# A change to a kernel

A Trainium2 kernel in Tile for eight cores. Each change is traced through the code before it is run; then its result is given, and at the end why.

## The inputs

From the reference program:

~~~python
kernel_name = 'mk_conv_seq_d1_conv_nchw64_c0af1e'
_drawn_inputs = setup_float32
def setup_float32(seed: int = 0):
    np.random.seed(seed)
    _w = jnp.asarray
    def _rec_inputs():
        import jax
        import jax.numpy as jnp
        _gk = jax.random.key(0)
        x = -0.000125 + 0.9999 * jax.random.normal(jax.random.fold_in(_gk, 1), (2, 64, 512, 512), jnp.float32)
        return x
    x = _rec_inputs()
    def _L0_conv_setup():
        import jax, jax.numpy as jnp
        import numpy as np
        from jax import lax
        _REC_LO = np.array([0.23037781330885523, 0.7148465705525415, 0.6308807679295904, -0.02798376941698385, -0.18703481171888114, 0.030841381835986965, 0.032883011666982945, -0.010597401784997278], dtype=np.float32)
        _DEC_LO = _REC_LO[::-1].copy()
        _DEC_HI = (_REC_LO * np.array([-1.0, 1.0] * 4, dtype=np.float32)).copy()
        _FLEN = 8
        _K = 0.1
        _LN_EPS = 1e-05
        def _dwt_last(x):
            pad = [(0, 0)] * (x.ndim - 1) + [(_FLEN - 1, _FLEN - 1)]
            xe = jnp.pad(x, pad, mode='symmetric')[..., 1:]
            L = xe.shape[-1]
            lhs = xe.reshape(-1, 1, L)
            rhs = jnp.stack([jnp.asarray(_DEC_LO[::-1]), jnp.asarray(_DEC_HI[::-1])])[:, None, :]
            y = lax.conv_general_dilated(lhs, rhs, window_strides=(2,), padding='VALID')
            y = y.reshape(x.shape[:-1] + (2, y.shape[-1]))
            return (y[..., 0, :], y[..., 1, :])
        def _dwt_axis(x, axis):
            x = jnp.swapaxes(x, axis, -1)
            a, d = _dwt_last(x)
            return (jnp.swapaxes(a, axis, -1), jnp.swapaxes(d, axis, -1))
        key = jax.random.key(0)
        k1, k2, k3 = jax.random.split(key, 3)
        B, C, H, W = (2, 64, 512, 512)
        x = jax.random.normal(k1, (B, C, H, W), dtype=jnp.float32)
        conv_w = jax.random.normal(k2, (C, C), dtype=jnp.float32) * (1.0 / np.sqrt(C))
        conv_b = jax.random.normal(k3, (C,), dtype=jnp.float32) * 0.01
        ln_w = jnp.ones((C,), dtype=jnp.float32)
        ln_b = jnp.zeros((C,), dtype=jnp.float32)
        return {'x': x, 'conv_w': conv_w, 'conv_b': conv_b, 'ln_w': ln_w, 'ln_b': ln_b}
    _L0_conv_all = _L0_conv_setup()
    _L0_conv_in = {k: v for k, v in _L0_conv_all.items() if k in ('conv_w', 'conv_b', 'ln_w', 'ln_b', )}
    del _L0_conv_all
    return {
        "x": x,
        "L0_conv_conv_w": _L0_conv_in["conv_w"],
        "L0_conv_conv_b": _L0_conv_in["conv_b"],
        "L0_conv_ln_w": _L0_conv_in["ln_w"],
        "L0_conv_ln_b": _L0_conv_in["ln_b"],
    }
def setup_float32(seed=0):
    import zlib
    import numpy as np
    out = dict(_drawn_inputs(seed))
    spreads = {'L0_conv_ln_w': (1.0, 0.2), 'L0_conv_ln_b': (0.0, 0.1)}
    factors = {'L0_conv_conv_b': 5.937}
    for name, (base, spread) in spreads.items():
        noise = np.random.default_rng([zlib.crc32(name.encode()), seed]).standard_normal(out[name].shape)
        drawn = base * np.exp(spread * noise) if base else spread * noise
        out[name] = jnp.asarray(drawn.astype(out[name].dtype))
    for name, factor in factors.items():
        out[name] = (out[name] * factor).astype(out[name].dtype)
    return out
def setup_inputs():
    return {k: jnp.asarray(v).astype(jnp.bfloat16) for k, v in setup_float32(0).items()}
~~~

## The kernel

This version passes the check below. Lines that stand in the diff are not repeated here, as marked.

~~~python
import numpy as np
import ml_dtypes
from concourse import mybir, bass
from concourse.libnrt import get_dma_mask_from_physical, logical_to_physical_core_id, PhysicalAddress
BF = mybir.dt.bfloat16
F32 = mybir.dt.float32
A = mybir.AluOpType
AF = mybir.ActivationFunctionType
NPBF = ml_dtypes.bfloat16
NU = 9
NR = 2 * NU
SETS = 2
ORD = [1, 4, 2, 6, 5, 3, 7]
NW = 259
REC_LO = np.array([0.23037781330885523, 0.7148465705525415, 0.6308807679295904, -0.02798376941698385,
                   -0.18703481171888114, 0.030841381835986965, 0.032883011666982945, -0.010597401784997278], np.float32)
DEC_HI = REC_LO * np.array([-1.0, 1.0] * 4, np.float32)
FLO = REC_LO
FHI = DEC_HI[::-1].copy()
def input_shard_spec():
    return {}
def _dwt_matrix(filt):
    m = np.zeros((512, NW), np.float32)
    for i in range(NW):
        for t in range(8):
            r = 2 * i - 6 + t
            if r < 0:
                r = -1 - r
            if r > 511:
                r = 1023 - r
            m[r, i] += filt[t]
    return m
def _resize_matrix():
    m = np.zeros((NW, 512), np.float32)
    for h in range(512):
        y = (h + 0.5) * NW / 512 - 0.5
        f = int(np.floor(y))
        t = y - f
        m[min(max(f, 0), NW - 1), h] += 1 - t
        m[min(max(f + 1, 0), NW - 1), h] += t
    return m
GT = [(0, 6), (6, 5), (11, 5)]
PERM = [1, 0] + list(range(2, NU))
COMBO = [(0, 0), (0, 1)] + [(1, j) for j in range(4)] + [(2, j) for j in range(2, 6)] + [(3, j) for j in range(4, 8)] + [(4, 6), (4, 7)]
def _unit_tables(n):
    lo, hi, res = _dwt_matrix(FLO), _dwt_matrix(FHI), _resize_matrix()
    r0 = 16 * (n % 32)
    xs = min(max(r0 - 8, 0), 480)
    hs = int(np.floor((r0 + 0.5) * NW / 512 - 0.5))
    ma = np.zeros((4, 32, 4, 2, 10), np.float32)
    for q in range(10):
        i = hs + q
        if not 0 <= i < NW:
            continue
        for f, m in enumerate((lo, hi)):
            col = m[:, i]
            assert np.abs(col[xs:xs + 32]).sum() >= np.abs(col).sum() * 0.9999
            for cc in range(4):
                ma[cc, :, cc, f, q] = col[xs:xs + 32]
    co = np.zeros((64, 2, 16, 2), np.float32)
    tot = np.zeros(16)
    for ci, (p, j) in enumerate(COMBO):
        for hh in range(2):
            i = hs + 2 * p + hh
            if not 0 <= i < NW:
                continue
            for h in range(2):
                co[:, hh, ci, h] = res[i, r0 + 2 * j + h]
                tot[2 * j + h] += res[i, r0 + 2 * j + h]
    assert np.allclose(tot, 1.0, atol=1e-5)
    return ma.reshape(128, 80), co.reshape(128, 32), (n // 32, xs, r0)
def _tables():
    tma = np.zeros((8, 128, NU, 80), np.float32)
    tco = np.zeros((8, 128, NU, 32), np.float32)
    tof = np.zeros((8, NU * 3), np.int32)
    cache = {}
    for pid in range(8):
        for u in range(NU):
            n = 63 if pid == 0 else (pid - 1) * NU + PERM[u]
            if n not in cache:
                cache[n] = _unit_tables(n)
            ma, co, of = cache[n]
            tma[pid, :, u] = ma
            tco[pid, :, u] = co
            tof[pid, 3 * u:3 * u + 3] = of
    return tma.reshape(8, 128, NU * 80), tco.reshape(8, 128, NU * 32), tof
def _band_w():
    lo, hi = _dwt_matrix(FLO), _dwt_matrix(FHI)
    wb = np.zeros((128, 2, 4, 2, 67), np.float32)
    for k in range(4):
        for w in range(128):
            l = lo[128 * k + w, 64 * k:64 * k + 67]
            g = hi[128 * k + w, 64 * k:64 * k + 67]
            wb[w, 0, k, 0], wb[w, 0, k, 1] = g, -g
            wb[w, 1, k, 0], wb[w, 1, k, 1] = l, l
    return wb
CH = [(0, 128), (128, 128), (256, 3)]
def _band_r():
    res = _resize_matrix()
    rw = np.zeros((128, 3, 512), np.float32)
    rng = []
    for a, (s, n) in enumerate(CH):
        rw[:n, a] = res[s:s + n]
# ... lines 104 to 109 stand in the diff
    x = ins["x"]
    pid = nc.partition_id()
    g = nc.gpsimd
    tma, tco, tof = _tables()
    rw, rng = _band_r()
    d_ma = nc.inline_tensor(tma.astype(NPBF), name="d_ma")
    d_co = nc.inline_tensor(tco.astype(NPBF), name="d_co")
    d_of = nc.inline_tensor(tof, name="d_of")
    d_wb = nc.inline_tensor(_band_w().reshape(128, -1).astype(NPBF), name="d_wb")
    d_rw = nc.inline_tensor(rw.reshape(128, -1).astype(NPBF), name="d_rw")
    selv = np.zeros((2, 64, 8, 8, 2), np.float32)
    for j in range(8):
        for h in range(2):
            selv[h, :, j, j, h] = 1.0 / 64
    d_sv = nc.inline_tensor(selv.reshape(128, 128).astype(NPBF), name="d_sv")
    lo2, hi2 = rng[2]
    NX = hi2 - lo2
    r3 = np.broadcast_to(rw[0:3, 2, lo2:hi2].T[None], (128, NX, 3)).reshape(128, NX * 3)
    d_r3 = nc.inline_tensor(np.ascontiguousarray(r3).astype(NPBF), name="d_r3")
    rsd = nc.dram_tensor("rsd", [NU, 8, 2, 512], BF, kind="Internal")
    cen = np.eye(64, dtype=np.float32) - 1.0 / 64
    d_ce = nc.inline_tensor(np.concatenate([cen, cen], 1).astype(NPBF), name="d_ce")
    arr = [[tc.alloc_semaphore(f"arr{s}_{r}") for r in range(1, 8)] for s in range(SETS)]
    credit = [[tc.alloc_semaphore(f"cr{s}_{r}") for r in range(1, 8)] for s in range(SETS)]
    got = [tc.alloc_semaphore(f"got{s}") for s in range(SETS)]
    NST = 4
    sent = [tc.alloc_semaphore(f"sent{j}") for j in range(NST)]
    from contextlib import ExitStack
    with ExitStack() as es:
        pool = es.enter_context(tc.sbuf_pool(name="sbuf", bufs=1))
        pxw = es.enter_context(tc.sbuf_pool(name="pxw", bufs=4))
        pxm = es.enter_context(tc.sbuf_pool(name="pxm", bufs=4))
        p2 = es.enter_context(tc.sbuf_pool(name="p2", bufs=2))
        p1 = es.enter_context(tc.sbuf_pool(name="p1", bufs=1))
        py = es.enter_context(tc.sbuf_pool(name="py", bufs=4))
        psa = es.enter_context(tc.psum_pool(name="psa", bufs=2))
        psu = es.enter_context(tc.psum_pool(name="psu", bufs=2))
        pse = es.enter_context(tc.psum_pool(name="pse", bufs=1))
        psb = es.enter_context(tc.psum_pool(name="psb", bufs=2))
        psv = es.enter_context(tc.psum_pool(name="psv", bufs=1))
        recv = [[pool.tile([128, 4, 512], BF, name=f"recv{s}_{r}") for r in range(1, 8)] for s in range(SETS)]
        stg = [pool.tile([128, 4, 512], BF, name=f"stg{j}") for j in range(NST)]
        ma = pool.tile([128, NU, 80], BF, name="ma")
        co = pool.tile([128, NU, 32], BF, name="co")
        of = pool.tile([1, NU * 3], mybir.dt.int32, name="of")
        wb = pool.tile([128, 2, 4, 2, 67], BF, name="wb")
        rwt = pool.tile([128, 2, 512], BF, name="rwt")
        sv = pool.tile([128, 8, 16], BF, name="sv")
        rt3 = pool.tile([128, NX, 3], BF, name="rt3")
        lnwh = pool.tile([128, 1], BF, name="lnwh")
        lnw = pool.tile([128, 1], F32, name="lnw")
        ce = pool.tile([64, 128], BF, name="ce")
        w64 = pool.tile([64, 64], BF, name="w64")
        wd1 = pool.tile([64, 64, 2], BF, name="wd1")
        wd2 = pool.tile([64, 2, 64], BF, name="wd2")
        cb = pool.tile([64, 1], BF, name="cb")
        w2 = pool.tile([128, 64], BF, name="w2")
        bd = pool.tile([128, 128], BF, name="bd")
        bc = pool.tile([128, 1], F32, name="bc")
        lnbh = pool.tile([128, 1], BF, name="lnbh")
        lnb = pool.tile([128, 1], F32, name="lnb")
        one = pool.tile([128, 1], F32, name="one")
        epst = pool.tile([128, 1], F32, name="epst")
        def setup_dma():
            q = nc.scalar
            q.dma_start(out=wb[:], in_=d_wb[:, :])
            q.dma_start(out=w64[:], in_=ins["L0_conv_conv_w"][:, :])
            q.dma_start(out=ce[:], in_=d_ce[:, :])
            q.dma_start(out=cb[:], in_=ins["L0_conv_conv_b"].rearrange("(c a) -> c a", a=1))
            q.dma_start(out=co[:], in_=d_co[bass.ds(pid, 1), :, :].rearrange("a p f -> (a p) f"))
            q.dma_start(out=rt3[:], in_=d_r3[:, :])
            q.dma_start(out=rwt[:], in_=d_rw[:, 0:1024])
            q.dma_start(out=sv[:], in_=d_sv[:, :])
            for h in range(2):
                q.dma_start(out=lnbh[64 * h:64 * h + 64], in_=ins["L0_conv_ln_b"].rearrange("(c a) -> c a", a=1))
                q.dma_start(out=lnwh[64 * h:64 * h + 64], in_=ins["L0_conv_ln_w"].rearrange("(c a) -> c a", a=1))
        def setup():
            nc.vector.memset(one[:], 1.0 + 1e-6)
            nc.vector.memset(epst[:], 1e-5)
            nc.vector.memset(bd[:], 0.0)
            for h in range(2):
                nc.vector.tensor_copy(wd1[:, :, h], w64[:])
                nc.vector.tensor_copy(wd2[:, h, :], w64[:])
            pw = psa.tile([128, 512], F32, name="pw", tag="a")
            nc.tensor.matmul(pw[:, 0:64], lhsT=wd1[:], rhs=ce[:, 0:64], start=True, stop=True)
            nc.vector.tensor_copy(w2[:], pw[:, 0:64])
            pw2 = psa.tile([128, 512], F32, name="pw2", tag="a")
            nc.tensor.matmul(pw2[:, 0:64], lhsT=wd2[:], rhs=ce[:, 0:64], start=True, stop=True)
            nc.vector.tensor_copy(bd[0:64, 0:64], pw2[0:64, 0:64])
            nc.vector.tensor_copy(bd[64:128, 64:128], pw2[64:128, 0:64])
            pw3 = psa.tile([128, 512], F32, name="pw3", tag="a")
            nc.tensor.matmul(pw3[:, 0:1], lhsT=ce[:], rhs=cb[:], start=True, stop=True)
            nc.vector.tensor_copy(bc[:], pw3[:, 0:1])
# ... lines 203 to 264 stand in the diff
                            lhs = P[:, k, 5 * f + p]
                            if k > 0 and f == 0:
                                nc.tensor.matmul(puv[:, :, 64 * k:64 * k + 3], lhsT=lhs, rhs=wb[:, f, k, :, 0:3], start=False, stop=False)
                                nc.tensor.matmul(puv[:, :, 64 * k + 3:64 * k + cols], lhsT=lhs, rhs=wb[:, f, k, :, 3:cols], start=False, stop=False)
                            else:
# ... lines 270 to 384 stand in the diff
            v = out.rearrange("b o (j two) w -> b two o j w", two=2)
            for two in range(2):
                nc.sync.dma_start(out=v[b, two, :, h0:h0 + 4, :], in_=t[64 * two:64 * two + 64])
        with tc.If(pid == 0) as cmp:
            def sig(rd, k):
                s = rd % SETS
                g.remote_sem_update_broadcast(credit[s][k], None, replica_group_size=8, release=[recv[s][k][:]])
# ... lines 392 to 417 stand in the diff
                    with tc.tile_critical(done={(got[s], 1): [recv[s][k]]}):
                        nc.sync.clobber_nop([nc.sync.lower_ap(recv[s][k][:])])
                        nc.sync.wait_ge(arr[s][k], 8 * (rd // SETS + 1)).then_inc(got[s], 1)
                    outd(k * NU + PERM[rd // 2], rd % 2, recv[s][k])
                    if i + D < len(seq):
                        sig(*seq[i + D])
        with cmp.Else():
            def off(u, t):
# ... lines 426 to 437 stand in the diff
                        for arm in g.switch_core_id(n=128):
                            me = arm.logical % 8
                            tgt = PhysicalAddress.from_phys(logical_to_physical_core_id(arm.logical - me))
                            if me == 0:
                                g.wait_ge(credit[s][0], 0)
                                continue
                            g.wait_ge(credit[s][me - 1], 2 * (rd // SETS + 1))
# ... lines 445 to 479 stand in the diff
                    g.wait_ge(credit[s][k], 2 * ((NR - s + SETS - 1) // SETS))
~~~

## The check

Each version is built for the chip and then run in the instruction-level simulator with its race detector on. The run must end, and the outputs must be finite and agree with the reference within bounds. A version can fail by a data race, a semaphore race, a deadlock, NaN or inf, wrong values, a read of memory that it has not written, or a refusal by the build. The simulator fills memory that was never written with NaN and refuses most reads of bytes that still belong to an earlier tile. Tile gives a tile its slot at its first write; tiles of one tag take their slots in the order in which the code first writes them, while other ready work may be reordered; a deadlock over slots is found when the kernel is built.

## Change 1, to the kernel above

~~~diff
--- before.py
+++ after.py
@@ -104,6 +104,56 @@
         nz = np.nonzero(np.abs(res[s:s + n]).sum(0))[0]
         rng.append((int(nz[0]), int(nz[-1]) + 1))
     return rw, rng
+PE, ACT, DVE, POOL, SP = "PE", "ACT", "DVE", "POOL", "SP"
+RES = {"xw": 4, "xm": 4, "G": 2, "a": 2, "P": 2, "u": 2, "e": 1, "s": 2, "q": 2, "T": 2, "b": 2, "v": 1,
+       "y": 4, "y2": 4, "R": 1, "st": 4}
+class Op:
+    pass
+class Sched:
+    def __init__(self):
+        self.ops = []
+        self.su = []
+    def op(self, u, eng, dur, fn, deps=(), lat=0.0, acq=(), rel=()):
+        o = Op()
+        o.u, o.fn, o.deps, o.lat, o.acq, o.rel = u, fn, list(deps), lat, acq, rel
+        o.eng = eng if isinstance(eng, dict) else {eng: dur}
+        o.flex = isinstance(eng, dict)
+        o.idx = len(self.ops)
+        o.done = None
+        self.ops.append(o)
+        return o
+    def emit(self):
+        free = dict.fromkeys((PE, ACT, DVE, POOL, SP), 0.0)
+        res = {k: [0.0] * n for k, n in RES.items()}
+        todo = list(self.ops)
+        order = []
+        while todo:
+            best = {}
+            for o in todo:
+                if o.u > todo[0].u + 4:
+                    break
+                if any(d.done is None for d in o.deps) or any(not res[r] for r in o.acq):
+                    continue
+                t0 = max([d.done + (0.15 if d.by != PE or PE not in o.eng else 0.0) for d in o.deps] + [min(res[r]) + 0.1 for r in o.acq] + [0.0])
+                for e, dur in o.eng.items():
+                    t = max(t0, free[e])
+                    key = (round(t, 2), o.u, o.idx)
+                    if e not in best or key < best[e][0]:
+                        best[e] = (key, o, t, dur)
+            e = min(best, key=lambda e: (best[e][2], best[e][2] + best[e][3]))
+            _, o, t, dur = best[e]
+            for r in o.acq:
+                res[r].remove(min(res[r]))
+            o.by = e
+            free[e] = t + dur
+            o.done = t + dur + o.lat
+            for r in o.rel:
+                res[r].append(o.done)
+            todo.remove(o)
+            order.append((t, len(order), o, e))
+        order.sort(key=lambda v: v[:2])
+        for _, _, o, e in order:
+            o.fn(e) if o.flex else o.fn()
 def kernel(tc, ins, outs):
     nc = tc.nc
     out = outs[0]
@@ -203,62 +253,83 @@
         def setup_late():
             nc.vector.tensor_copy(lnb[:], lnbh[:])
             nc.vector.tensor_copy(lnw[:], lnwh[:])
-        def load_w(b, xs, qs):
-            xw = []
-            for g0, gn in GT:
-                tl = pxw.tile([128, 6, 512], BF, name="xw")
-                src = x.rearrange("b (g cc) h w -> b cc h g w", cc=4)[bass.ds(b, 1), :, bass.ds(xs, 32), g0:g0 + gn, :]
-                for cc in range(4):
-                    qs[cc % len(qs)].dma_start(out=tl[32 * cc:32 * cc + 32, 0:gn], in_=src[0, cc])
-                xw.append(tl)
-            return xw
-        def load_m(b, r0):
-            xm = []
-            for hf in range(2):
-                tl = pxm.tile([128, 4, 512], BF, name="xm")
-                src = x[bass.ds(b, 1), :, bass.ds(r0 + 8 * hf, 8), :].rearrange("b c (j two) w -> b two c j w", two=2)
-                for h in range(2):
-                    nc.sync.dma_start(out=tl[64 * h:64 * h + 64], in_=src[0, h])
-                xm.append(tl)
-            return xm
+        def dma_w(tl, t, b, xs, qs):
+            g0, gn = GT[t]
+            src = x.rearrange("b (g cc) h w -> b cc h g w", cc=4)[bass.ds(b, 1), :, bass.ds(xs, 32), g0:g0 + gn, :]
+            for cc in range(4):
+                qs[cc % len(qs)].dma_start(out=tl[32 * cc:32 * cc + 32, 0:gn], in_=src[0, cc])
+        def dma_m(tl, hf, b, r0):
+            src = x[bass.ds(b, 1), :, bass.ds(r0 + 8 * hf, 8), :].rearrange("b c (j two) w -> b two c j w", two=2)
+            for h in range(2):
+                nc.sync.dma_start(out=tl[64 * h:64 * h + 64], in_=src[0, h])
+        def evac(e, o, i):
+            if e == ACT:
+                nc.scalar.activation(o, i, AF.Copy)
+            else:
+                nc.vector.tensor_copy(o, i)
         def build_g(u):
             G = p2.tile([128, 32, 64], BF, name="G")
             g.tensor_tensor(out=G[:], in0=w2[:, None, :].broadcast_to([128, 32, 64]),
                             in1=co[:, u, :, None].broadcast_to([128, 32, 64]), op=A.mult)
             return G
+        R50 = float(np.sqrt(50.0))
         class Unit:
-            def __init__(self, u, xw, emit):
-                self.u, self.xw, self.emit = u, xw, emit
-            def stage_a(self):
-                u, xw = self.u, self.xw
-                P = p2.tile([128, 4, 10, 64, 2], BF, name="P")
-                self.P = P
-                ei = 0
-                for t, (g0, gn) in enumerate(GT):
-                    for k in range(4):
+            pass
+        def unit_ops(sch, u, emit, load_w1, load_m, first=False, pre=None, late=None):
+            U = Unit()
+            U.xw, U.xm, U.ys, U.y2, U.st = {}, {}, {}, {}, {}
+            op = sch.op
+            ein = {ACT: 0.43, DVE: 0.55}
+            def l_w(t):
+                U.xw[t] = pxw.tile([128, 6, 512], BF, name="xw")
+                load_w1(U.xw[t], t)
+            lw = [op(u, SP, 0.9 if first else 1.85, lambda t=t: l_w(t), lat=2.8, acq=["xw"]) for t in range(3)]
+            if pre:
+                sch.su = [op(u, DVE, 2.0, pre, deps=lw, lat=0.5)]
+            su = sch.su
+            if late:
+                op(u, DVE, 0.2, late, deps=su, lat=0.5)
+            def l_m(hf):
+                U.xm[hf] = pxm.tile([128, 4, 512], BF, name="xm")
+                load_m(U.xm[hf], hf)
+            lm = [op(u, SP, 1.25, lambda hf=hf: l_m(hf), lat=3.0, acq=["xm"]) for hf in range(2)]
+            def mk_g():
+                U.G = build_g(u)
+            og = op(u, POOL, 4.5, mk_g, deps=su, acq=["G"])
+            ae, ams, cms, dms = [], [], [], []
+            for t, (g0, gn) in enumerate(GT):
+                for k in range(4):
+                    h = {}
+                    def a_mm(t=t, k=k, gn=gn, h=h):
+                        if t == 0 and k == 0:
+                            U.P = p2.tile([128, 4, 10, 64, 2], BF, name="P")
                         pa = psa.tile([128, 512], F32, name="pa", tag="a")
+                        h["pa"] = pa
                         for gi in range(gn):
-                            nc.tensor.matmul(pa[:, 80 * gi:80 * gi + 80], lhsT=xw[t][:, gi, 128 * k:128 * k + 128],
+                            nc.tensor.matmul(pa[:, 80 * gi:80 * gi + 80], lhsT=U.xw[t][:, gi, 128 * k:128 * k + 128],
                                              rhs=ma[:, u, :], start=True, stop=True)
-                        o = P[:, k, :, 4 * g0:4 * (g0 + gn), :].rearrange("w f c h -> w c f h")
-                        i = pa[:, 0:80 * gn].rearrange("w (c f h) -> w c f h", f=10, h=2)
-                        if ei % 2 == 0:
-                            nc.scalar.activation(o, i, AF.Copy)
-                        else:
-                            nc.vector.tensor_copy(o, i)
-                        ei += 1
-                        yield
-            def stage_b(self):
-                P = self.P
-                s = p2.tile([128, 5, 256], BF, name="s")
-                sR = p2.tile([128, 5, NX], BF, name="sR")
-                self.s, self.sR = s, sR
-                pe = pse.tile([128, 512], F32, name="pe", tag="e")
-                pev = pe[:, 0:30].rearrange("m (p s w) -> m p s w", p=5, s=2)
-                R50 = float(np.sqrt(50.0))
-                for p in range(5):
-                    pu = psu.tile([128, 512], F32, name="pu", tag="u")
-                    puv = pu[:].rearrange("m (s w) -> m s w", s=2)
+                    m = op(u, PE, 0.055 * gn, a_mm, deps=[lw[t]] + ams[-1:], acq=["a"] + (["P"] if t == 0 and k == 0 else []),
+                           rel=["xw"] if k == 3 else [])
+                    ams.append(m)
+                    def a_ev(e, k=k, g0=g0, gn=gn, h=h):
+                        o = U.P[:, k, :, 4 * g0:4 * (g0 + gn), :].rearrange("w f c h -> w c f h")
+                        i = h["pa"][:, 0:80 * gn].rearrange("w (c f h) -> w c f h", f=10, h=2)
+                        evac(e, o, i)
+                    ae.append(op(u, ein, None, a_ev, deps=[m], rel=["a"]))
+            bms, mult = [], []
+            for p in range(5):
+                n = 256 if p < 4 else 271
+                h = {}
+                def b_mm(p=p, h=h):
+                    P = U.P
+                    if p == 0:
+                        U.s = p2.tile([128, 5, 256], BF, name="s")
+                        U.sR = p2.tile([128, 5, NX], BF, name="sR")
+                        pe = pse.tile([128, 512], F32, name="pe", tag="e")
+                        U.pev = pe[:, 0:30].rearrange("m (p s w) -> m p s w", p=5, s=2)
+                    pt = psu.tile([128, 512], F32, name="pu", tag="u")
+                    puv = pt[:].rearrange("m (s w) -> m s w", s=2)
+                    h["puv"] = puv
                     for k in range(4):
                         cols = 67 if k < 3 else 64
                         for f in range(2):
@@ -270,115 +341,128 @@
                                 nc.tensor.matmul(puv[:, :, 64 * k:64 * k + cols], lhsT=lhs, rhs=wb[:, f, k, :, 0:cols],
                                                  start=(k == 0 and f == 0), stop=(k == 3 and f == 1))
                             if k == 3:
-                                nc.tensor.matmul(pev[:, p], lhsT=lhs, rhs=wb[:, f, k, :, 64:67], start=(f == 0), stop=(f == 1))
-                    n = 256 if p < 4 else 271
-                    sq = p2.tile([128, 2, 272], BF, name="sq")
-                    q = p2.tile([128, 272], BF, name="q")
-                    ln = p2.tile([128, 272], F32, name="ln")
-                    nc.scalar.activation(sq[:, :, 0:256], puv, AF.Square, scale=R50)
+                                nc.tensor.matmul(U.pev[:, p], lhsT=lhs, rhs=wb[:, f, k, :, 64:67], start=(f == 0), stop=(f == 1))
+                bm = op(u, PE, 0.85, b_mm, deps=ae + bms[-1:] + su, acq=["u"] + (["s", "e"] if p == 0 else []), rel=["P"] if p == 4 else [])
+                def b_sq(p=p, h=h):
+                    h["sq"] = p2.tile([128, 2, 272], BF, name="sq")
+                    h["q"] = p2.tile([128, 272], BF, name="q")
+                    h["ln"] = p2.tile([128, 272], F32, name="ln")
+                    nc.scalar.activation(h["sq"][:, :, 0:256], h["puv"], AF.Square, scale=R50)
                     if p == 4:
-                        nc.scalar.activation(sq[:, :, 256:271].rearrange("m s (p w) -> m p s w", w=3), pev, AF.Square, scale=R50)
-                    yield
-                    nc.vector.tensor_tensor(out=q[:, 0:n], in0=sq[:, 0, 0:n], in1=sq[:, 1, 0:n], op=A.add)
-                    yield
-                    nc.scalar.activation(ln[:, 0:n], q[:, 0:n], AF.Ln, bias=one[:])
-                    yield
-                    nc.scalar.activation(q[:, 0:n], ln[:, 0:n], AF.Exp, scale=-1.0)
-                    yield
-                    nc.vector.tensor_tensor(out=s[:, p], in0=puv[:, 0, :], in1=q[:, 0:256], op=A.mult)
-                qe = p1.tile([128, 5, 3], F32, name="qe")
-                me = p1.tile([128, 5, NX, 3], F32, name="me")
-                nc.vector.tensor_tensor(out=qe[:], in0=pev[:, :, 0, :], in1=q[:, 256:271].rearrange("m (p w) -> m p w", w=3), op=A.mult)
-                yield
-                nc.vector.tensor_tensor(out=me[:], in0=qe[:, :, None, :].broadcast_to([128, 5, NX, 3]),
+                        nc.scalar.activation(h["sq"][:, :, 256:271].rearrange("m s (p w) -> m p s w", w=3), U.pev, AF.Square, scale=R50)
+                bms.append(bm)
+                sqo = op(u, ACT, 0.48 if p < 4 else 0.58, b_sq, deps=[bm], acq=["q"])
+                ado = op(u, DVE, 0.2, lambda h=h, n=n: nc.vector.tensor_tensor(
+                    out=h["q"][:, 0:n], in0=h["sq"][:, 0, 0:n], in1=h["sq"][:, 1, 0:n], op=A.add), deps=[sqo])
+                lno = op(u, ACT, 0.4, lambda h=h, n=n: nc.scalar.activation(h["ln"][:, 0:n], h["q"][:, 0:n], AF.Ln, bias=one[:]), deps=[ado])
+                exo = op(u, ACT, 0.31, lambda h=h, n=n: nc.scalar.activation(h["q"][:, 0:n], h["ln"][:, 0:n], AF.Exp, scale=-1.0), deps=[lno])
+                def b_mul(p=p, h=h):
+                    nc.vector.tensor_tensor(out=U.s[:, p], in0=h["puv"][:, 0, :], in1=h["q"][:, 0:256], op=A.mult)
+                    if p == 4:
+                        U.qe = p1.tile([128, 5, 3], F32, name="qe")
+                        nc.vector.tensor_tensor(out=U.qe[:], in0=U.pev[:, :, 0, :],
+                                                in1=h["q"][:, 256:271].rearrange("m (p w) -> m p w", w=3), op=A.mult)
+                mult.append(op(u, DVE, 0.335 if p < 4 else 0.43, b_mul, deps=[exo], rel=["u", "q"] + (["e"] if p == 4 else [])))
+            def x_me():
+                U.me = p1.tile([128, 5, NX, 3], F32, name="me")
+                nc.vector.tensor_tensor(out=U.me[:], in0=U.qe[:, :, None, :].broadcast_to([128, 5, NX, 3]),
                                         in1=rt3[:, None, :, :].broadcast_to([128, 5, NX, 3]), op=A.mult)
-                yield
+            def x_red():
                 with nc.allow_low_precision(reason="bf16 matmul operand"):
-                    nc.vector.tensor_reduce(out=sR[:], in_=me[:], op=A.add, axis=mybir.AxisListType.X)
-            def back(self):
-                u, s, sR, G, xm = self.u, self.s, self.sR, self.G, self.xm
-                T = p2.tile([128, 2, 1024], BF, name="T")
-                for hf in range(2):
-                    for a, (c0, cn) in enumerate(CH[:2]):
+                    nc.vector.tensor_reduce(out=U.sR[:], in_=U.me[:], op=A.add, axis=mybir.AxisListType.X)
+            xme = op(u, DVE, 0.18, x_me, deps=[mult[4]])
+            xre = op(u, DVE, 0.18, x_red, deps=[xme])
+            te = {0: [], 1: []}
+            for hf in range(2):
+                for a in range(2):
+                    h = {}
+                    def c_mm(hf=hf, a=a, h=h):
+                        if hf == 0 and a == 0:
+                            U.T = p2.tile([128, 2, 1024], BF, name="T")
+                        c0, cn = CH[a]
                         pt = psb.tile([128, 512], F32, name="pt", tag="b")
+                        h["pt"] = pt
                         for idx, (p, lo_, ln_, dst) in enumerate(
                                 ((1, 2, 4, 0), (0, 0, 2, 0), (2, 6, 2, 2)) if hf == 0 else ((3, 10, 4, 0), (2, 8, 2, 0), (4, 14, 2, 2))):
-                            nc.tensor.matmul(pt[:, 128 * dst:128 * (dst + ln_)], lhsT=s[:, p, c0:c0 + cn],
-                                             rhs=G[:, 2 * lo_:2 * (lo_ + ln_), :], start=(idx == 0), stop=(idx == 2))
-                        if a == 0:
-                            nc.scalar.activation(T[:, a, 512 * hf:512 * hf + 512], pt[:], AF.Copy)
-                        else:
-                            nc.vector.tensor_copy(T[:, a, 512 * hf:512 * hf + 512], pt[:])
-                        yield
-                pv = psv.tile([128, 512], F32, name="pv", tag="v")
-                self.ys = []
-                pend = []
-                def flush(keep):
-                    while len(pend) > keep:
-                        kind, j, y, y2 = pend.pop(0)
-                        jj = j % 4
-                        if kind == 0:
-                            nc.vector.tensor_tensor(out=y2[:, jj - 1:jj + 1], in0=y[:, jj - 1:jj + 1], in1=y[:, jj - 1:jj + 1], op=A.mult)
-                        else:
-                            nc.tensor.matmul(pv[0:16, :], lhsT=sv[:, j, :], rhs=y2[:, jj, :], start=(j == 0), stop=(j == 7))
-                for hf in range(2):
-                    y = py.tile([128, 4, 512], BF, name="y")
-                    self.ys.append(y)
-                    y2 = p2.tile([128, 4, 512], BF, name="y2")
-                    for jj in range(4):
-                        j = 4 * hf + jj
+                            nc.tensor.matmul(pt[:, 128 * dst:128 * (dst + ln_)], lhsT=U.s[:, p, c0:c0 + cn],
+                                             rhs=U.G[:, 2 * lo_:2 * (lo_ + ln_), :], start=(idx == 0), stop=(idx == 2))
+                    cm = op(u, PE, 0.55, c_mm, deps=mult[0:3] + [og] if hf == 0 else mult[2:5] + [og] + cms[-1:],
+                            acq=["b"] + (["T"] if hf == 0 and a == 0 else []))
+                    cms.append(cm)
+                    def c_ev(e, hf=hf, a=a, h=h):
+                        evac(e, U.T[:, a, 512 * hf:512 * hf + 512], h["pt"][:])
+                    te[hf].append(op(u, {ACT: 0.48, DVE: 0.6}, None, c_ev, deps=[cm], rel=["b"]))
+            vm = []
+            for hf in range(2):
+                yo = []
+                for jj in range(4):
+                    j = 4 * hf + jj
+                    h = {}
+                    def d_mm(j=j, hf=hf, jj=jj, h=h):
+                        if jj == 0:
+                            U.ys[hf] = py.tile([128, 4, 512], BF, name="y")
                         pyt = psb.tile([128, 512], F32, name="pyt", tag="b")
-                        nc.tensor.matmul(pyt[:], lhsT=bd[:], rhs=xm[hf][:, jj, :], start=True, stop=False)
-                        for a, (c0, cn) in enumerate(CH[:2]):
+                        h["pyt"] = pyt
+                        nc.tensor.matmul(pyt[:], lhsT=bd[:], rhs=U.xm[hf][:, jj, :], start=True, stop=False)
+                        for a in range(2):
                             lo_, hi_ = rng[a]
-                            nc.tensor.matmul(pyt[:, lo_:hi_], lhsT=T[:, a, 128 * j:128 * j + 128], rhs=rwt[:, a, lo_:hi_],
+                            nc.tensor.matmul(pyt[:, lo_:hi_], lhsT=U.T[:, a, 128 * j:128 * j + 128], rhs=rwt[:, a, lo_:hi_],
                                              start=False, stop=False)
                         cs = [ci for ci in range(16) if COMBO[ci][1] == j]
                         for ci in cs:
-                            nc.tensor.matmul(pyt[:, lo2:hi2], lhsT=G[:, 2 * ci:2 * ci + 2, :], rhs=sR[:, COMBO[ci][0], :],
+                            nc.tensor.matmul(pyt[:, lo2:hi2], lhsT=U.G[:, 2 * ci:2 * ci + 2, :], rhs=U.sR[:, COMBO[ci][0], :],
                                              start=False, stop=(ci == cs[-1]))
-                        nc.scalar.activation(y[:, jj, :], pyt[:], AF.Identity, bias=bc[:])
-                        yield
-                        flush(4)
-                        if jj % 2 == 1:
-                            pend += [(0, j, y, y2), (1, j - 1, y, y2), (1, j, y, y2)]
-                flush(4)
-                yield
-                flush(2)
-                yield
-                flush(0)
-                yield
-                lv = p1.tile([16, 512], F32, name="lv")
-                rs = p1.tile([16, 512], BF, name="rs")
-                nc.scalar.activation(lv[:], pv[0:16, :], AF.Ln, bias=epst[0:16])
-                nc.scalar.activation(rs[:], lv[:], AF.Exp, scale=-0.5)
-                nc.sync.dma_start(out=rsd[u].rearrange("j h w -> (j h) w"), in_=rs[:])
-                R = p1.tile([128, 8, 512], BF, name="R")
+                    dm = op(u, PE, 0.62, d_mm, deps=te[hf] + [xre, lm[hf]] + dms[-1:], acq=["b"] + (["y"] if jj == 0 else []),
+                            rel=(["xm"] if jj == 3 else []) + (["G", "T", "s"] if j == 7 else []))
+                    dms.append(dm)
+                    def d_ev(e, hf=hf, jj=jj, h=h):
+                        if e == ACT:
+                            nc.scalar.activation(U.ys[hf][:, jj, :], h["pyt"][:], AF.Identity, bias=bc[:])
+                        else:
+                            nc.vector.tensor_scalar(U.ys[hf][:, jj, :], h["pyt"][:], bc[:], None, op0=A.add)
+                    yo.append(op(u, {ACT: 0.57, DVE: 0.62}, None, d_ev, deps=[dm], rel=["b"]))
+                for pr in range(2):
+                    def y_sq(hf=hf, pr=pr):
+                        U.y2[hf, pr] = py.tile([128, 2, 512], BF, name="y2", bufs=4)
+                        v = U.ys[hf][:, 2 * pr:2 * pr + 2]
+                        nc.vector.tensor_tensor(out=U.y2[hf, pr][:], in0=v, in1=v, op=A.mult)
+                    ysq = op(u, DVE, 0.6, y_sq, deps=yo[2 * pr:2 * pr + 2], acq=["y2"])
+                    def v_mm(hf=hf, pr=pr):
+                        if hf == 0 and pr == 0:
+                            U.pv = psv.tile([128, 512], F32, name="pv", tag="v")
+                        for i in range(2):
+                            j = 4 * hf + 2 * pr + i
+                            nc.tensor.matmul(U.pv[0:16, :], lhsT=sv[:, j, :], rhs=U.y2[hf, pr][:, i, :], start=(j == 0), stop=(j == 7))
+                    vm.append(op(u, PE, 0.53, v_mm, deps=[ysq] + vm[-1:], acq=["v"] if hf == 0 and pr == 0 else [], rel=["y2"]))
+            def r_ln():
+                U.lv = p1.tile([16, 512], F32, name="lv")
+                nc.scalar.activation(U.lv[:], U.pv[0:16, :], AF.Ln, bias=epst[0:16])
+            def r_ex():
+                U.rs = p1.tile([16, 512], BF, name="rs")
+                nc.scalar.activation(U.rs[:], U.lv[:], AF.Exp, scale=-0.5)
+            def r_wr():
+                nc.sync.dma_start(out=rsd[u].rearrange("j h w -> (j h) w"), in_=U.rs[:])
+            def r_rd():
+                U.R = p1.tile([128, 8, 512], BF, name="R")
                 for h in range(2):
-                    nc.sync.dma_start(out=R[64 * h:64 * h + 64], in_=rsd[u, None, :, h, :].broadcast_to([64, 8, 512]))
-                self.R = R
-                yield
-            def tail(self):
-                for hf in range(2):
-                    st = self.emit.buf(hf)
-                    for jj in (0, 2):
-                        nc.vector.tensor_tensor(out=st[:, jj:jj + 2], in0=self.ys[hf][:, jj:jj + 2],
-                                                in1=self.R[:, 4 * hf + jj:4 * hf + jj + 2], op=A.mult)
-                        yield
-                    nc.vector.tensor_scalar(st[:], st[:], lnw[:], lnb[:], op0=A.mult, op1=A.add)
-                    nc.vector.tensor_scalar(st[:], st[:], 0.0, None, op0=A.max)
-                    self.emit.done(hf, st)
-                    yield
-        def run(*gens):
-            work = [[gen, cnt, 0, off, end] for gen, cnt, off, end in gens if gen is not None]
-            while work:
-                w = min(work, key=lambda e: e[3] + (e[4] - e[3]) * (e[2] + 1) / e[1])
-                try:
-                    next(w[0])
-                    w[2] += 1
-                except StopIteration:
-                    work.remove(w)
-        NA, NF, NB, NT = 13, 23, 17, 7
+                    nc.sync.dma_start(out=U.R[64 * h:64 * h + 64], in_=rsd[u, None, :, h, :].broadcast_to([64, 8, 512]))
+            rl = op(u, ACT, 0.57, r_ln, deps=vm[-1:], rel=["v"])
+            rx = op(u, ACT, 0.52, r_ex, deps=[rl])
+            rw_ = op(u, SP, 0.3, r_wr, deps=[rx], lat=2.0)
+            rr = op(u, SP, 1.2, r_rd, deps=[rw_], lat=3.5, acq=["R"])
+            for hf in range(2):
+                mo = []
+                for pr in range(2):
+                    def t_mul(hf=hf, pr=pr):
+                        if pr == 0:
+                            U.st[hf] = emit.buf(u, hf)
+                        nc.vector.tensor_tensor(out=U.st[hf][:, 2 * pr:2 * pr + 2], in0=U.ys[hf][:, 2 * pr:2 * pr + 2],
+                                                in1=U.R[:, 4 * hf + 2 * pr:4 * hf + 2 * pr + 2], op=A.mult)
+                    mo.append(op(u, DVE, 0.6, t_mul, deps=[rr] + mo[-1:], acq=["st"] if pr == 0 else [],
+                                 rel=(["y"] if pr == 1 else []) + (["R"] if pr == 1 and hf == 1 else [])))
+                t1 = op(u, DVE, 0.72, lambda hf=hf: nc.vector.tensor_scalar(U.st[hf][:], U.st[hf][:], lnw[:], lnb[:], op0=A.mult, op1=A.add), deps=mo)
+                t2 = op(u, DVE, 0.6, lambda hf=hf: nc.vector.tensor_scalar(U.st[hf][:], U.st[hf][:], 0.0, None, op0=A.max), deps=[t1])
+                op(u, POOL, 0.5, lambda hf=hf: emit.done(u, hf, U.st[hf]), deps=[t2], lat=6.0, rel=["st"])
         def outd(n, hf, t):
             b = n // 32
             h0 = ((n % 32) * 16 + 8 * hf) // 2
@@ -392,26 +476,23 @@
             seq = [(rd, k - 1) for rd in range(NR) for k in ORD]
             D = 7 * SETS
             class Own:
-                def buf(self, hf):
+                def buf(self, u, hf):
                     return stg[hf]
-                def done(self, hf, st):
+                def done(self, u, hf, st):
                     outd(63, hf, st)
-            nc.scalar.preload_act_table_set("natural_log_exp_and_others")
-            nc.scalar.dma_start(out=ma[:], in_=d_ma[bass.ds(pid, 1), :, :].rearrange("a p f -> (a p) f"))
-            xw = load_w(1, 480, (nc.sync,))
-            xm = load_m(1, 496)
-            setup_dma()
-            setup()
-            setup_late()
-            with tc.manual_schedule(engines={mybir.EngineType.Pool}):
+            ET = mybir.EngineType
+            with tc.manual_schedule(engines={ET.Pool}):
                 for i in range(min(D, len(seq))):
                     sig(*seq[i])
-            own = Unit(0, xw, Own())
-            own.xm, own.G = xm, build_g(0)
-            run((own.stage_a(), NA, 0.0, 1.0))
-            run((own.stage_b(), NF, 0.0, 1.0))
-            run((own.back(), NB, 0.0, 1.0))
-            run((own.tail(), NT, 0.0, 1.0))
+            with tc.manual_schedule(engines={ET.PE, ET.Activation, ET.DVE, ET.SP}):
+                nc.scalar.preload_act_table_set("natural_log_exp_and_others")
+                nc.scalar.dma_start(out=ma[:], in_=d_ma[bass.ds(pid, 1), :, :].rearrange("a p f -> (a p) f"))
+                setup_dma()
+                setup()
+                setup_late()
+                sch = Sched()
+                unit_ops(sch, 0, Own(), lambda tl, t: dma_w(tl, t, 1, 480, (nc.sync,)), lambda tl, hf: dma_m(tl, hf, 1, 496))
+                sch.emit()
             with tc.manual_schedule(engines={mybir.EngineType.SP, mybir.EngineType.Pool}):
                 for i, (rd, k) in enumerate(seq):
                     s = rd % SETS
@@ -426,12 +507,10 @@
                 return nc.values_load(of[0:1, 3 * u + t:3 * u + t + 1], engines=[mybir.EngineType.SP], min_val=0, max_val=(1, 480, 496)[t],
                                       skip_runtime_bounds_check_because="table constants")
             class Snd:
-                def __init__(self, u):
-                    self.u = u
-                def buf(self, hf):
-                    return stg[(2 * self.u + hf) % NST]
-                def done(self, hf, st):
-                    rd = 2 * self.u + hf
+                def buf(self, u, hf):
+                    return stg[(2 * u + hf) % NST]
+                def done(self, u, hf, st):
+                    rd = 2 * u + hf
                     s = rd % SETS
                     sm = sent[rd % NST]
                     with tc.tile_critical(done={(sm, 8): [st] + recv[s]}):
@@ -445,35 +524,34 @@
                             m0 = get_dma_mask_from_physical(arm.pa.phys, tgt.phys)
                             mask = (0x00FF if me % 2 == 0 else 0xFF00) if m0 == 0xFFFF else m0
                             g.remote_dma(recv[s][me - 1][:], st[:], arr[s][me - 1], sm, pid=tgt.pnc, routing_id=tgt.rid, dma_engine_mask=mask)
-            units = [None] * NU
-            def prep_w(u):
-                units[u] = Unit(u, load_w(off(u, 0), off(u, 1), (nc.sync,)), Snd(u))
-            def prep_m(u):
-                units[u].xm = load_m(off(u, 0), off(u, 2))
-                units[u].G = build_g(u)
-            nc.scalar.preload_act_table_set("natural_log_exp_and_others")
-            nc.scalar.dma_start(out=ma[:], in_=d_ma[bass.ds(pid, 1), :, :].rearrange("a p f -> (a p) f"))
+            ET = mybir.EngineType
             n1 = (pid * NU + (PERM[0] - NU)).with_bounds(min_val=PERM[0], max_val=6 * NU + PERM[0])
             k1 = n1 % 32
             b1 = (n1 // 32).with_bounds(min_val=0, max_val=1)
-            units[0] = Unit(0, load_w(b1, (k1 * 16 - 8).with_bounds(min_val=8, max_val=472), (nc.sync, nc.scalar)), Snd(0))
-            setup_dma()
-            nc.sync.dma_start(out=of[:], in_=d_of[bass.ds(pid, 1), :])
-            units[0].xm = load_m(b1, (k1 * 16).with_bounds(min_val=16, max_val=480))
-            setup()
-            units[0].G = build_g(0)
-            setup_late()
-            ET = mybir.EngineType
+            xs1 = (k1 * 16 - 8).with_bounds(min_val=8, max_val=472)
+            r01 = (k1 * 16).with_bounds(min_val=16, max_val=480)
+            def lw1(u, tl, t):
+                if u == 0:
+                    dma_w(tl, t, b1, xs1, (nc.sync, nc.scalar))
+                else:
+                    dma_w(tl, t, off(u, 0), off(u, 1), (nc.sync,))
+            def lm1(u, tl, hf):
+                if u == 0:
+                    dma_m(tl, hf, b1, r01)
+                else:
+                    dma_m(tl, hf, off(u, 0), off(u, 2))
             with tc.manual_schedule(engines={ET.PE, ET.Activation, ET.DVE, ET.Pool, ET.SP}):
-                def gen(i, f, *r):
-                    return (getattr(units[i], f)() if 0 <= i < NU else None,) + r
-                for u in range(NU + 3):
-                    if 1 <= u + 1 < NU:
-                        prep_w(u + 1)
-                    if 1 <= u - 1 < NU:
-                        prep_m(u - 1)
-                    run(gen(u, "stage_a", NA, 0.0, 1.0), gen(u - 1, "stage_b", NF, 0.0, 1.0),
-                        gen(u - 2, "back", NB, 0.0, 0.9), gen(u - 3, "tail", NT, 0.4, 1.0))
+                nc.scalar.preload_act_table_set("natural_log_exp_and_others")
+                nc.scalar.dma_start(out=ma[:], in_=d_ma[bass.ds(pid, 1), :, :].rearrange("a p f -> (a p) f"))
+                g.dma_start(out=of[:], in_=d_of[bass.ds(pid, 1), :])
+                def pre():
+                    setup_dma()
+                    setup()
+                sch = Sched()
+                for u in range(NU):
+                    unit_ops(sch, u, Snd(), lambda tl, t, u=u: lw1(u, tl, t), lambda tl, hf, u=u: lm1(u, tl, hf), first=(u == 0),
+                             pre=pre if u == 0 else None, late=setup_late if u == 0 else None)
+                sch.emit()
         with tc.tile_critical():
             for s in range(SETS):
                 for k in range(7):
~~~

### Trace

1. Hunks in order.
   - Module level: adds `RES`, `Op` and `Sched`. `emit` list-schedules ops on a time model and calls them in order of start time.
   - Second hunk: `load_w`/`load_m` become `dma_w`/`dma_m` filling a given tile (tags xw, xm). `evac` is added. Stage a becomes ops (tags a, P).
   - Third hunk: stage b (tags u, e, s, sR, sq, q, ln, qe, me), back (T, b, y, y2, v, lv, rs, R) and tail (`stg`) become ops. `y2` shrinks to [128,2,512] with `bufs=4` in `py`.
   - Fourth hunk, core 0: `buf`/`done` take `u`. The credit signals come first, then a manual block over PE, Activation, DVE and SP.
   - Last two hunks, workers: `Snd` takes `u`. `of` now loads from Pool. `off` is read per tile. `pre` runs setup as an op. One `Sched` covers nine units.

2. Is the emitted order consistent with the dependences? `t0` is at least `d.done` for every dependence, and `d.done = t + dur + lat` with a positive duration. Sorting by `t` puts each producer before its consumer. `free[e]` only rises, so each engine's order is kept. `o.by` is set before any dependent reads `d.by`, because `d.done is None` skips the op first. Closed by that test.

3. Do tokens match slots? `RES` gives xw 4 and xm 4 (pools of 4), G, P, T, s, q 2 (p2 is 2), a, u, b 2, e and v 1, y and y2 4, R 1, st 4 (`NST = 4`). A token is retaken at `min(res[r]) + 0.1`, after the releasing op's end, so releasing ops are emitted before acquiring ones.
   Last users: xw at the k==3 matmuls, P at `b_mm` p==4, u and q at `b_mul`, e at p==4, G/T/s at j==7, y at `t_mul` pr==1, y2 at `v_mm`. `ams`, `bms`, `dms`, `vm` and `mo` chain these, so no later reader exists. `sq` and `ln` are read before the `b_mul` that returns q. `sR` is read by the `d_mm` ops that end at j==7, so the s token bounds it.

4. The setup tiles `pw`, `pw2`, `pw3` use tag "a" without a token. Can they deadlock when `pre` lands among the stage a tiles?
   By hand for unit 0: loads start at 0.1, 1.0, 1.9 and end at 3.8, 4.7, 5.6. `a_mm` (0,0) starts at 3.95 and (0,1) at 4.28. The first evacuation goes to ACT at 4.43, the second to DVE at 4.76. `a_mm` (0,2) is at 4.96, its evacuation on ACT at 5.44. `a_mm` (0,3) is at 5.41, done 5.74, evacuation possible at 5.89. `pre` is ready at 5.75 and takes DVE, so the (0,3) evacuation goes to ACT at 5.89, after `pre` in the code.
   At `pre`, one slot holds pa(0,3) and the other is free after the 5.44 evacuation, so `pw` gets it. `pw2` either reuses `pw`'s slot after the copy to `w2`, or waits for pa(0,3), whose reader is on ACT. Ahead of that reader ACT has only finished evacuations and the DMA issues of `setup_dma`, none waiting on `pw2`. No DVE evacuation sits behind the `w2` copy holding a slot. The cycle does not form.

5. Is anything from `pre` read before it is written? `build_g` (`w2`, `co`) and `b_mm` (`wb`) depend on `su`, done at 8.25. `one`, `rt3`, `bd`, `bc`, `sv` and `epst` are used only downstream of `b_mm`. `lnw` and `lnb` are written by `late` at about 8.4, far before the first tail. Stage a reads only `ma`, loaded before the scheduler runs. On core 0 all setup precedes `sch`.

6. `c_mm` with hf==0, a==1 has no link to a==0, which alone creates `U.T`. Could a==1 go first when no T token exists? T is taken after s by the same unit, both have 2, and both return at the same `d_mm` j==7. A unit holding s therefore finds a T token already free. The two ops then tie on `t` and the lower `idx` wins, so a==0 is first.

7. Could R be returned while hf 0 still needs it? `t_mul` hf0/pr0 goes at t, hf1/pr0 may follow at t+0.6, hf0/pr1 (ready t+0.75) at t+1.2, hf1/pr1 (ready t+1.35) at t+1.8. With equal times the lower index wins, so the releasing op is last. The first trip and the ninth unit have the same shape.

8. Untokened one-slot tiles: `qe`, `me`, `lv`, `rs`. The next `qe` needs e back, then five rounds of p, while `x_me` and `x_red` follow 0.15 after their inputs. `r_wr` queues on SP behind at most a load of 1.85, well under a unit's span. No successor overtakes its reader.

9. Does `emit` ever find `best` empty? Loads and G have no unit dependence except tokens, and at equal times the key picks the lowest `u`. b and u tokens return through ops needing only DVE or ACT and, for u, a q token, which `b_mul` returns too. A tail needs only R and st, whose releasers are always ready in turn. No token cycle shows.

10. Accumulation: `puv` starts once at k==0, f==0. `pev` groups follow each other, and the Trainium skill's PSUM page says the first-matmul flag clears bits and not data, so finished groups stay. `pv` has its bank alone and `vm` keeps j from 0 to 7 with `i` matching `sv[:, j, :]`. Bank total is 2+2+1+2+1 = 8.

11. Operands: `tensor_scalar` on `pyt` with `bc` is an SBUF fp32 [128,1] scalar and one PSUM input on VectorE. Pool gets no PSUM. `y2` space is 4×2 KiB against 2×4 KiB before, so the total is unchanged.

12. Messages: `stg[(2 * u + hf) % NST]` reuse at unit u+2 is held by `done={(sm, 8): [st] + recv[s]}`. Sends keep round order, since hf 0's chain ends first. Core 0's first credits wait for nothing that the workers send, so issuing them first cannot block. The bodies between are left out of the diff. `of` is loaded before SP's first `off`, and u==0 avoids it.

13. The riskiest new access is `pw2` in tag "a" amid open `pa` tiles. ACT's evacuation at 5.89 and the `w2` copy close it. No fault is established, so the forecast is a pass, with residual doubt over slots during the reordered schedule.

Verdict before the run: it passes the check (chance of passing: 77 in 100).

### Result

The version passed the check.

## Why change 1 passed

A near version read memory that it had not written, or went out of bounds:

~~~text
concourse.bass_interp.WorkerFailure: Worker process crashed during simulation: 2 (exit code 1), 3 (exit code 1), 4 (exit code 1), 6 (exit code 1), 7 (exit code 1), 8 (exit code 1)
Worker 2 raised RuntimeError: Attempt to read data for sbuf tensor w2_166 (id: 38) accessed memory that's uninitialized
(The other workers' errors are in this exception's `raised`, and on stderr.)
~~~

From that version to this one (the hunks that bear on the fault; 2 others are left out):

~~~diff
--- before.py
+++ after.py
@@ -113,4 +113,5 @@
     def __init__(self):
         self.ops = []
+        self.su = []
     def op(self, u, eng, dur, fn, deps=(), lat=0.0, acq=(), rel=()):
         o = Op()
@@ -275,5 +276,5 @@
         class Unit:
             pass
-        def unit_ops(sch, u, emit, load_w1, load_m, first=False):
+        def unit_ops(sch, u, emit, load_w1, load_m, first=False, pre=None, late=None):
             U = Unit()
             U.xw, U.xm, U.ys, U.y2, U.st = {}, {}, {}, {}, {}
@@ -284,4 +285,9 @@
                 load_w1(U.xw[t], t)
             lw = [op(u, SP, 0.9 if first else 1.85, lambda t=t: l_w(t), lat=2.8, acq=["xw"]) for t in range(3)]
+            if pre:
+                sch.su = [op(u, DVE, 2.0, pre, deps=lw, lat=0.5)]
+            su = sch.su
+            if late:
+                op(u, DVE, 0.2, late, deps=su, lat=0.5)
             def l_m(hf):
                 U.xm[hf] = pxm.tile([128, 4, 512], BF, name="xm")
@@ -290,5 +296,5 @@
             def mk_g():
                 U.G = build_g(u)
-            og = op(u, POOL, 4.5, mk_g, acq=["G"])
+            og = op(u, POOL, 4.5, mk_g, deps=su, acq=["G"])
             ae, ams, cms, dms = [], [], [], []
             for t, (g0, gn) in enumerate(GT):
@@ -337,5 +343,5 @@
                             if k == 3:
                                 nc.tensor.matmul(U.pev[:, p], lhsT=lhs, rhs=wb[:, f, k, :, 64:67], start=(f == 0), stop=(f == 1))
-                bm = op(u, PE, 0.85, b_mm, deps=ae + bms[-1:], acq=["u"] + (["s", "e"] if p == 0 else []), rel=["P"] if p == 4 else [])
+                bm = op(u, PE, 0.85, b_mm, deps=ae + bms[-1:] + su, acq=["u"] + (["s", "e"] if p == 0 else []), rel=["P"] if p == 4 else [])
                 def b_sq(p=p, h=h):
                     h["sq"] = p2.tile([128, 2, 272], BF, name="sq")
@@ -544,7 +544,12 @@
                 nc.scalar.preload_act_table_set("natural_log_exp_and_others")
                 nc.scalar.dma_start(out=ma[:], in_=d_ma[bass.ds(pid, 1), :, :].rearrange("a p f -> (a p) f"))
+                g.dma_start(out=of[:], in_=d_of[bass.ds(pid, 1), :])
+                def pre():
+                    setup_dma()
+                    setup()
                 sch = Sched()
                 for u in range(NU):
-                    unit_ops(sch, u, Snd(), lambda tl, t, u=u: lw1(u, tl, t), lambda tl, hf, u=u: lm1(u, tl, hf), first=(u == 0))
+                    unit_ops(sch, u, Snd(), lambda tl, t, u=u: lw1(u, tl, t), lambda tl, hf, u=u: lm1(u, tl, hf), first=(u == 0),
+                             pre=pre if u == 0 else None, late=setup_late if u == 0 else None)
                 sch.emit()
         with tc.tile_critical():
~~~

The easiest place to break is the order between `setup` and the first readers of what it writes. Under `tc.manual_schedule` the listed engines, here all five on the workers, issue in code order, and `build_g` on Pool reads `w2`, which `setup` fills by `nc.vector.tensor_copy(w2[:], pw[:, 0:64])`.

In the near version `og` had no dependence (`mk_g, acq=["G"]`); where it called `setup()` stands in the hunks left out. On the time model `og` starts at about 0.1, and `build_g` is the only reader of `w2`, so the message shows that `build_g(0)` was emitted before the copy into `w2`. No earlier write existed for Tile to order the read after. The message names exactly this: tensor `w2_166`, "uninitialized".

This version makes setup an op, `sch.su = [op(u, DVE, 2.0, pre, deps=lw, lat=0.5)]`, and gives it as a dependence: `op(u, POOL, 4.5, mk_g, deps=su, acq=["G"])`, and `+ su` in `bm`. `emit` places an op only after its dependences are done, so every reader of `w2`, `co`, `wb` and `one` is emitted after `pre`. Stage a needs only `ma`, loaded before the scheduler.

`pre` also takes tag "a" tiles without a token; the copies and evacuations that free those slots are all emitted ahead of, or on an engine independent of, the waiter. That the `bm` edge was needed too is not run.

On a chip. No chip run of this version is shown, and a pass in the simulator leaves that open.

The trace in hindsight. Step 5 decided it: `build_g` and `b_mm` depend on `su`, and the near run shows what the lack of the first of these edges does. Step 13 instead called `pw2` the riskiest access.

Step 8's "behind at most a load of 1.85" holds on the model against the loads of later units: at equal times the key `(round(t, 2), o.u, o.idx)` prefers the lower unit, so `r_wr` waits only for the load under way. It leaves out that an earlier unit's `r_rd` (1.2) would also go first if it were ready; the later `rs` write still waits for `r_wr` under Tile.

Step 9 is false in "Loads and G have no unit dependence except tokens" as to G: every `og` of the workers also has `deps=su`, an op of unit 0. That op needs only unit 0's loads, so no cycle follows.

Step 4's times recount correctly on the model (`pre` at 5.75, DVE taken). Its list of what stands ahead on ACT leaves out unit 0's `x` loads, half of which `dma_w` issues on `nc.scalar`; they do not wait on `pw2` either.

The pass settles the slot doubt of steps 4, 6 and 9 for the build. Step 12 rested partly on lines of `done` that the diff leaves out.

To carry over. When straight-line setup is folded into a scheduler that reorders emission, check that each op reading a setup tile is emitted after the op that writes it, best by a dependence on that op, above all ops on an otherwise idle engine such as `build_g` on Pool.
